# Graph attention layer with layer norms and feed-forward networks over nodes

A Trainium2 kernel in raw Bass, and a series of changes to it. Each change is traced through the code, then its result is given.

The kernel works on units of 256 rows: node units first, then edge units. Each step of the pipeline runs different stages for up to five successive units on the sync, vector, scalar, GpSimd and tensor queues. The node steps in `m_body` also carry the edge work in named gaps: gathering rows, norms, scores, exponentials and a running scan into `aT`, which the sync queue later copies into the two `aC` buffers for the product with `Wo`. Many per-unit buffers come in pairs chosen by the parity of the unit, such as `xin`, `res` and `mv`. Order between the queues comes only from semaphores, whose awaited counts are, after the set-up, mostly computed from the unit number.

## The inputs

The reference program's inputs, by name, type and shape:

~~~text
x: float32 [10000, 512]
src: int32 [2500]
dst: int32 [2500]
L0_gnn_Wq: float32 [512, 512]
L0_gnn_Wk: float32 [512, 512]
L0_gnn_Wv: float32 [512, 512]
L0_gnn_Wo: float32 [512, 512]
L0_gnn_ln1_g: float32 [512]
L0_gnn_ln1_b: float32 [512]
L0_gnn_ln2_g: float32 [512]
L0_gnn_ln2_b: float32 [512]
L0_gnn_W1: float32 [512, 32]
L0_gnn_b1: float32 [32]
L0_gnn_W2: float32 [32, 512]
L0_gnn_b2: float32 [512]
L0_ffn_w_up: float32 [32, 512]
L0_ffn_w_down: float32 [512, 32]
~~~

## The kernel

This version passes the check below. Parts that the changes do not touch are left out, as marked.

~~~python
import concourse.bass as bass
from concourse import mybir
from contextlib import ExitStack
def gnn_ffn_kernel(nc, x, src, dst, Wq, Wk, Wv, Wo, ln1_g, ln1_b, ln2_g, ln2_b, W1, b1, W2, b2, w_up, w_down, out):
    F32, F32R, BF16, I32 = mybir.dt.float32, mybir.dt.float32r, mybir.dt.bfloat16, mybir.dt.int32
    ALU, ACT, AX = mybir.AluOpType, mybir.ActivationFunctionType, mybir.AxisListType
    P = 128
    N, D = x.shape
    E = src.shape[0]
    H, FF = 8, W1.shape[1]
    KC = D // P
    ROWS = 2 * P
    NODE_UNITS = -(-N // ROWS)
    LAST_BASE = N - ROWS
    EDGE_UNITS = -(-E // ROWS)
    ETILES = 2 * EDGE_UNITS
    EPAD = EDGE_UNITS * ROWS
    UNITS = NODE_UNITS + EDGE_UNITS
    EPS = 1e-5
    MAGIC = 1.5 * 2.0 ** 23
    NEG = -3.0e38
    SKIP = 1 << 20
    MSTEP0 = 4
    MLEN = 3
    M_ITERS = EDGE_UNITS
    NSTEP0 = MSTEP0 + MLEN * (M_ITERS + 1)
    SET_G = 11
    LO = 32
    HP = LO + H
    F_ITERS = (EDGE_UNITS - 2) // 2
# ... lines 31 to 33 left out
    sb = lambda shape, dt=F32: es.enter_context(nc.sbuf_tensor(f"sb{next(serial)}", shape, dt))
    ps = lambda: es.enter_context(nc.psum_tensor(f"bank{next(serial)}", [P, 512], F32))
    sem = lambda name: es.enter_context(nc.semaphore(name))
    two = lambda shape, dt=F32: [sb(shape, dt), sb(shape, dt)]
    with es:
# ... lines 39 to 87 left out
        TP, FB, SMQ, SMZ, EB = [ps(), ps()], [ps(), ps()], ps(), ps(), [ps(), ps()]
        wo_in, w_in, l_in, qkv_in, blo_in, set_v, set_g, set_pe, set_a = (sem(n) for n in ("wo_in", "w_in", "l_in", "qkv_in", "blo_in", "set_v", "set_g", "set_pe", "set_a"))
        xload = [sem("xload0"), sem("xload1")]
        odone = [sem("odone0"), sem("odone1")]
        sdone = [sem("sdone0"), sem("sdone1")]
        A_bn, A_mv, R_t, R_s = sem("A_bn"), sem("A_mv"), sem("R_t"), sem("R_s")
        xn_s, xg1_s, xb_s, hlo_s, lists_s = (sem(n) for n in ("xn_s", "xg1_s", "xb_s", "hlo_s", "lists_s"))
        xt_pe, xT_s, z_s, hT_s, f_s = (sem(n) for n in ("xt_pe", "xT_s", "z_s", "hT_s", "f_s"))
        s_s, mneg_s, sq2_s, t2_s, r2_s, sg_s = (sem(n) for n in (
            "s_s", "mneg_s", "sq2_s", "t2_s", "r2_s", "sg_s"))
        x1_s, m3neg_s, um_s, sq3_s, t3_s, r3_s = (sem(n) for n in (
            "x1_s", "m3neg_s", "um_s", "sq3_s", "t3_s", "r3_s"))
        F_c, K_s = sem("F_c"), sem("K_s")
        qm_s, xq_pe, xqT_s, up_s = sem("qm_s"), sem("xq_pe"), sem("xqT_s"), sem("up_s")
        G_c, G_d, q2_s, q2_pe, q2T_s, dn_s, res_s = (sem(n) for n in (
            "G_c", "G_d", "q2_s", "q2_pe", "q2T_s", "dn_s", "res_s"))
        egl, eb_s, emv_s, etr_s, er_s, eh_s = (sem(n) for n in ("egl", "eb_s", "emv_s", "etr_s", "er_s", "eh_s"))
        et_pe, hTe_s, qk_pe, kq_s, prod_s, e_pe = (sem(n) for n in ("et_pe", "eT_s", "qk_pe", "kq_s", "prod_s", "e_pe"))
        sm_c, dd_s, wc_s, abh_s, ab_s, v_pe, vS_s, bc_pe, wv_s, sc_s = (sem(n) for n in (
            "sm_c", "dd_s", "wc_s", "abh_s", "ab_s", "v_pe", "vS_s", "bc_pe", "wv_s", "sc_s"))
# ... lines 108 to 111 left out
        def bc_rows(t, n):
            return t[:].unsqueeze(1).broadcast_to([P, n, D])
        def bc_last(t, n):
            return t[:].unsqueeze(2).broadcast_to([P, 2, n])
        def back(q, par, k):
            n = par - k
            return q + n // 2, n % 2
        def num(q, par):
            return 2 * q + par
        def at_least(eng, sm, value):
            if not (isinstance(value, int) and value <= 0):
                eng.wait_ge(sm, value)
        def m_step(h, r, t):
            c = MLEN * r + t
            return MSTEP0 // 2 + MLEN * h + c // 2, c % 2
        def live_at(step):
            return lambda k: 0 <= step - k < UNITS
        always = lambda k: True
        nothing = lambda: None
        @block.sync
        def _(sp):
            col = lambda v: v.rearrange("(k p) -> p k", p=P)
            mat = lambda m: m.rearrange("(k p) f -> p k f", p=P)
            row = lambda v: v.unsqueeze(0)
            def load(q, par, base):
                u = num(q, par)
                at_least(sp, xn_s, 2 * (u - 1))
                at_least(sp, xb_s, u - 1)
                sp.dma_start(xin[par][:], x[base, :].rearrange("(j p) d -> p j d", p=P)).then_inc(xload[par], 16)
            def store(q, par, lo):
                sp.wait_ge(res_s, 2 * num(q, par) + 2)
                for j in range(2):
                    sp.dma_start(out[lo(j), :], res[par][:, j, :]).then_inc(odone[par], 16)
# ... lines 145 to 156 left out
            sp.dma_start(brow, row(ln1_b)).then_inc(w_in, 16)
            sp.wait_ge(set_v, 3)
            full = E // P
            rest = E - full * P
# ... lines 161 to 169 left out
            for t, v in ((wk_sb, Wk), (wq_sb, Wq), (wv_sb, Wv)):
                sp.dma_start(t[:], mat(v)).then_inc(qkv_in, 16)
            sp.wait_ge(set_v, 11)
            sp.dma_start(w2e[3 * FF + 1:, :].bitcast(F32), w2lo[3 * FF:3 * FF + 1, :]).then_inc(blo_in, 16)
            for step in range(MSTEP0):
                q, par = divmod(step + 2, 2)
                load(q, par, rows(q, par))
                if step >= 3:
                    q, par = divmod(step - 3, 2)
                    store(q, par, orow(q, par))
            with sp.Fori(MSTEP0 // 2, NODE_UNITS // 2 - 2) as i:
                for par in range(2):
                    load(i + 1, par, rows(i + 1, par))
                    qs, ps_ = back(i, par, 3)
                    store(qs, ps_, orow(qs, ps_))
            h = NODE_UNITS // 2 - 2
            load(h + 1, 0, rows(h + 1, 0))
            store(*back(h, 0, 3), orow(*back(h, 0, 3)))
            load(h + 1, 1, bass.ds(LAST_BASE, ROWS))
            sp.wait_ge(qk_pe, 4 * M_ITERS)
            sp.dma_start(wo_sb[:], mat(Wo)).then_inc(wo_in, 16)
            sp.wait_ge(sc_s, 4 * M_ITERS + 4)
            def load_aT(k):
                if k > 1:
                    sp.wait_ge(o_pe, 2 * (k - 1))
                sp.dma_start(aC[k % 2], aT[:, :, k * ROWS + 1:(k + 1) * ROWS + 1]).then_inc(aC_s[k % 2], 16)
            load_aT(0)
            load_aT(1)
            for u in range(NODE_UNITS - 6, NODE_UNITS):
                q, par = divmod(u, 2)
                if u > NODE_UNITS - 6:
                    load_aT(u - (NODE_UNITS - 7))
                if u < NODE_UNITS - 1:
                    store(q, par, orow(q, par))
                else:
                    sp.wait_ge(odone[0], 32 * (NODE_UNITS // 2))
                    store(q, par, lambda j: bass.ds(LAST_BASE + j * P, P))
            for k in range(7, EDGE_UNITS):
                load_aT(k)
        @block.vector
        def _(dve):
            V = nc.vector
# ... lines 212 to 223 left out
            def stage_A(q, par):
                dve.wait_ge(xload[par], 16 * q + 16)
                for j in range(2):
                    V.bn_stats(st[par][:, j, :], xin[par][:, j, :]).then_inc(A_bn, 1)
            def aggregate(q, par):
                u = num(q, par)
                for j in range(2):
                    dve.wait_ge(A_bn, 2 * u + 1 + j)
                    dve.nop(nofuse=True)
                    V.bn_aggr(mv[par][:, j, :], st[par][:, j, :]).then_inc(A_mv, 1)
# ... lines 234 to 241 left out
                                           ALU.mult, ALU.add).then_inc(y_s, 1)
                for j in range(2):
                    dve.wait_ge(y_s, 2 * k + 1 + j)
                    V.bn_stats(st[par][:, j, :], y[:, j, :]).then_inc(A_bn, 1)
            def stage_C(q, par, j):
                u = num(q, par)
                if j == 0:
                    dve.wait_ge(xg1_s, u + 1)
                    at_least(dve, sq2_s, 2 * u)
                dve.wait_ge(f_s, 2 * u + 1 + j)
                V.scalar_tensor_tensor(s[:, j, :], FB[j][:], 1.0, xg1[:, j, :], ALU.mult, ALU.add,
                                       accum_out=ssum[par][:, j:j + 1]).then_inc(s_s, 1)
            def s_mean(q, par):
                u = num(q, par)
                dve.wait_ge(s_s, 2 * u + 2)
                V.tensor_scalar(mneg[par][:], ssum[par][:], -1.0 / D, None, ALU.mult).then_inc(mneg_s, 1)
            def stage_D(q, par, j):
                u = num(q, par)
                if j == 0:
                    dve.wait_ge(mneg_s, u + 1)
                    at_least(dve, x1_s, 2 * u)
                V.scalar_tensor_tensor(sg[:, j, :], s[:, j, :], mneg[par][:, j:j + 1], g2_bc[:], ALU.add,
                                       ALU.mult).then_inc(sg_s, 1)
            def stage_E(q, par):
                u = num(q, par)
                dve.wait_ge(sg_s, 2 * u + 2)
                dve.wait_ge(r2_s, u + 1)
                dve.wait_ge(xb_s, u + 1)
                at_least(dve, res_s, 2 * (u - 1))
                for j in range(2):
                    V.scalar_tensor_tensor(x1[par][:, j, :], sg[:, j, :], r2[par][:, j:j + 1], xb[par][:, j, :],
                                           ALU.mult, ALU.add, accum_out=xsum[par][:, j:j + 1]).then_inc(x1_s, 1)
            def x1_mean(q, par):
                u = num(q, par)
                dve.wait_ge(x1_s, 2 * u + 2)
                V.tensor_scalar(m3neg[par][:], xsum[par][:], -1.0 / D, None, ALU.mult).then_inc(m3neg_s, 1)
            def stage_F1(q, par):
                u = num(q, par)
                dve.wait_ge(um_s, 2 * u + 2)
                V.tensor_reduce(am[:], um[:], AX.X, ALU.max, apply_absolute_value=True).then_inc(F_c, 1)
            def stage_F2(q, par, n):
                u = num(q, par)
                dve.wait_ge(F_c, 4 * u + n)
                if n == 1:
                    dve.wait_ge(r3_s, u + 1)
                    V.tensor_tensor(amr[:], am[:], r3[par][:], ALU.mult).then_inc(F_c, 1)
                elif n == 2:
                    V.tensor_scalar(amr[:], amr[:], EPS, None, ALU.max).then_inc(F_c, 1)
# ... lines 290 to 331 left out
            def hidden_low(q, par):
                u = num(q, par)
                dve.wait_ge(hT_s, 2 * u + 2)
                V.tensor_tensor(hTe[par][FF:2 * FF, :], hfull[FF:, :], hTe[par][FF:2 * FF, :].bitcast(F32),
                                ALU.subtract).then_inc(hlo_s, 1)
            def step(q, par, live=always, k=None, edge_result=False, gaps={}):
                gap = lambda name: gaps.get(name, nothing)()
                unit = lambda n: back(q, par, n)
                run = lambda n, stage, *a: stage(*unit(n), *a) if live(n) else None
                if k is None:
                    run(0, stage_A)
                    gap("stats")
                    run(4, stage_H, edge_result)
                    run(0, aggregate)
                else:
                    run(0, stage_A_edge, k)
                    run(0, aggregate)
                    run(4, stage_H, edge_result)
                gap("A")
                run(2, stage_E)
                run(1, hidden_low)
                run(2, x1_mean)
                gap("E")
                for n in (1, 2, 3):
                    run(3, stage_G, n)
                run(1, stage_C, 0)
                run(3, stage_G, 4)
                run(1, stage_C, 1)
                run(3, stage_G, 5)
                run(1, s_mean)
                run(3, stage_G, 6)
                gap("G6")
                run(3, stage_G, 7)
                gap("G7")
                run(3, stage_G, 8)
                run(2, stage_F1)
                gap("F1")
                run(1, stage_D, 0)
                run(2, stage_F2, 1)
                run(1, stage_D, 1)
                for n in (2, 3, 4):
                    run(2, stage_F2, n)
            def edge_stats(i):
                dve.wait_ge(egl, 64 * i + 64)
                for j in range(4):
                    V.bn_stats(est[:, j, :], eg[:, j, :]).then_inc(eb_s, 1)
                for j in range(4):
                    dve.wait_ge(eb_s, 4 * i + 1 + j)
                    dve.nop(nofuse=True)
                    V.bn_aggr(emv[:, j, :], est[:, j, :]).then_inc(emv_s, 1)
# ... lines 382 to 406 left out
            def edge_low(i):
                dve.wait_ge(abh_s, i + 1)
                V.tensor_tensor(ab[LO:, :, :], abf[LO:, :, :], ab[LO:, :, :].bitcast(F32),
                                ALU.subtract).then_inc(ab_s, 1)
            def edge_weigh(i, m):
                dve.wait_ge(vS_s, 2 * i + 1 + m // 2)
                dve.wait_ge(bc_pe, 4 * i + 1 + m)
                V.tensor_tensor(wv[m % 2][:], EB[m % 2][:, 0:ROWS], vS[:, m, :], ALU.mult).then_inc(wv_s, 1)
            def edge_scan(i, m):
                dve.wait_ge(wv_s, 4 * i + 1 + m)
                V.tensor_tensor_scan(aT[:, m, bass.ds(i * ROWS + 1, ROWS)], EB[m % 2][:, ROWS:2 * ROWS], wv[m % 2][:],
                                     aT[:, m, bass.ds(i * ROWS, 1)], ALU.mult, ALU.add).then_inc(sc_s, 1)
# ... lines 419 to 461 left out
            V.tensor_scalar(wu_t, wu_raw, wsr[0:FF, 0:1], MAGIC, ALU.mult, ALU.add)
            V.tensor_scalar(wdf, wdf, wsr[:, 1:2], MAGIC, ALU.mult, ALU.add).then_inc(set_v, 1)
            dve.wait_ge(set_v, 14)
            V.tensor_scalar(wu_t, wu_t, MAGIC, 1.0, ALU.subtract, ALU.min)
            V.tensor_scalar(wdf, wdf, MAGIC, 1.0, ALU.subtract, ALU.min).then_inc(set_v, 1)
            dve.wait_ge(set_v, 15)
            V.tensor_scalar(wu_q[:], wu_t, -1.0, None, ALU.max)
            V.tensor_scalar(wd_q[:, :, 0, :], wd_raw[:], -1.0, None, ALU.max)
            V.tensor_scalar(wd_q[:, :, 1, :], wd_raw[:], -1.0, None, ALU.max).then_inc(set_v, 1)
            for t in range(1, MSTEP0):
                step(*divmod(t, 2), live_at(t), gaps={"A": edge_lists if t == 1 else nothing})
            def m_body(h, r, first=False, last=False):
                i = 2 * h + r
                now = lambda f, *a: nothing if last else lambda: f(i, *a)
                before = lambda f, *a: nothing if first else lambda: f(i - 1, *a)
                seq = lambda *fs: lambda: [f() for f in fs]
                step(*m_step(h, r, 0), gaps={"E": now(edge_stats), "F1": before(edge_exponents)})
                step(*m_step(h, r, 1), gaps={"E": before(edge_weights), "F1": before(edge_low)})
                step(*m_step(h, r, 2), gaps={"stats": before(edge_weigh, 0), "A": before(edge_scan, 0),
                                             "E": seq(before(edge_weigh, 1), before(edge_weigh, 2),
                                                      before(edge_scan, 1), before(edge_scan, 2)),
                                             "G6": before(edge_weigh, 3), "G7": before(edge_scan, 3)})
# ... lines 484 to 492 left out
                step(*divmod(t, 2), k=t - NODE_UNITS)
            with dve.Fori(2, F_ITERS) as i:
                for par in range(2):
                    step(NODE_UNITS // 2 + i, par, k=2 * i + par, edge_result=True)
            for t in range(UNITS - 2, UNITS + 4):
                step(*divmod(t, 2), live_at(t), k=t - NODE_UNITS, edge_result=True)
        @block.scalar
        def _(act):
            A = nc.scalar
            def normalise(q, par, edge):
                u = num(q, par)
                act.wait_ge(R_s, u + 1)
                at_least(act, xg1_s, u)
                at_least(act, xt_pe, 2 * u)
                rows = y if edge else xin[par]
                for j in range(2):
                    A.activation(xn[:, j, :], rows[:, j, :], ACT.Identity, bias=Rm[par][:, j:j + 1],
                                 scale=R[par][:, j:j + 1]).then_inc(xn_s, 1)
            def quantise(q, par):
                u = num(q, par)
                act.wait_ge(K_s, u + 1)
                at_least(act, xq_pe, 2 * u)
                for j in range(2):
                    A.activation(qm[:, j, :], um[:, j, :], ACT.Identity, bias=posmagic[:],
                                 scale=K[par][:, j:j + 1]).then_inc(qm_s, 1)
            def evict_xqT(q, par):
                u = num(q, par)
                at_least(act, up_s, u)
                for b in range(2):
                    act.wait_ge(xq_pe, 2 * u + 1 + b)
                    A.activation(xqT[:, 2 * b:2 * b + 2, :].rearrange("p k r -> p (k r)"), TP[b][:], ACT.Identity,
                                 bias=negmagic[:]).then_inc(xqT_s, 1)
            def square_s(q, par):
                u = num(q, par)
                act.wait_ge(mneg_s, u + 1)
                for j in range(2):
                    A.activation(junk[:, j, :], s[:, j, :], ACT.Square, bias=mneg[par][:, j:j + 1],
                                 accum_out=ss2[par][:, j:j + 1]).then_inc(sq2_s, 1)
            def centre_x1(q, par):
                u = num(q, par)
                act.wait_ge(m3neg_s, u + 1)
                for j in range(2):
                    A.activation(um[:, j, :], x1[par][:, j, :], ACT.Identity,
                                 bias=m3neg[par][:, j:j + 1]).then_inc(um_s, 1)
            def square_x1(q, par):
                act.wait_ge(m3neg_s, num(q, par) + 1)
                for j in range(2):
                    A.activation(junk[:, 2 + j, :], x1[par][:, j, :], ACT.Square, bias=m3neg[par][:, j:j + 1],
                                 accum_out=ss3[par][:, j:j + 1]).then_inc(sq3_s, 1)
            def evict_xT(q, par):
                u = num(q, par)
                at_least(act, z_s, u)
                for b in range(2):
                    act.wait_ge(xt_pe, 2 * u + 1 + b)
                    A.activation(xT[:, 2 * b:2 * b + 2, :].rearrange("p k r -> p (k r)"), TP[b][:],
                                 ACT.Copy).then_inc(xT_s, 1)
            def evict_q2T(q, par):
                act.wait_ge(q2_pe, num(q, par) + 1)
                at_least(act, dn_s, 2 * num(q, par))
                A.activation(q2T[:], SMQ[0:2 * FF, 64:64 + P // 2].bitcast(BF16), ACT.Copy).then_inc(q2T_s, 1)
            def relu(q, par):
                u = num(q, par)
                act.wait_ge(z_s, u + 1)
                at_least(act, f_s, 2 * (u - 1))
                at_least(act, hlo_s, u)
                A.activation(hTe[par][0:3 * FF, :], SMZ[0:3 * FF, 0:ROWS], ACT.Relu, bias=c1_col[:]).then_inc(hT_s, 1)
                A.activation(hfull[FF:, :], SMZ[FF:2 * FF, 0:ROWS], ACT.Relu, bias=c1_col[FF:2 * FF]).then_inc(hT_s, 1)
            def step(q, par, live=always, edge=False, gaps={}):
                gap = lambda name: gaps.get(name, nothing)()
                run = lambda n, stage, *a: stage(*back(q, par, n), *a) if live(n) else None
                gap("start")
                run(1, relu)
                gap("relu")
                run(3, evict_xqT)
                run(0, normalise, edge)
                gap("xn")
                run(2, square_x1)
                gap("sq3")
                run(2, centre_x1)
                gap("um")
                run(0, evict_xT)
                gap("xT")
                run(3, evict_q2T)
                gap("q2T")
                run(1, square_s)
                gap("sq2")
                run(2, quantise)
                gap("qm")
            def edge_norm(i):
                act.wait_ge(er_s, i + 1)
                for j in range(4):
                    A.activation(eg[:, j, :], eg[:, j, :], ACT.Identity, bias=erm[:, j:j + 1],
                                 scale=er[:, j:j + 1]).then_inc(eh_s, 1)
            def edge_hT(i, r):
                act.wait_ge(et_pe, 4 * i + 1 + r)
                A.activation(hT[:, r // 2, 2 * (r % 2):2 * (r % 2) + 2, :].rearrange("p k r -> p (k r)"),
                             EB[r % 2][:], ACT.Copy).then_inc(hTe_s, 1)
            def edge_kq(i, m):
                act.wait_ge(qk_pe, 4 * i + 1 + m)
                at_least(act, prod_s, 4 * i - 1 + m)
                A.activation(kq[m % 2][:].rearrange("p s r -> p (s r)"), EB[m % 2][:], ACT.Copy).then_inc(kq_s, 1)
            def edge_v(i, r):
                act.wait_ge(v_pe, 2 * i + 1 + r)
                A.activation(vS[:, 2 * r:2 * r + 2, :].rearrange("p k r -> p (k r)"), EB[r][:],
                             ACT.Copy).then_inc(vS_s, 1)
            def edge_exp(i):
                act.wait_ge(dd_s, 2 * i + 2)
                A.activation(wc[:].rearrange("p s r -> p (s r)"), dd[:].rearrange("p s r -> p (s r)"), ACT.Exp,
                             scale=float(D // H) ** -0.5).then_inc(wc_s, 1)
            def edge_high(i):
                act.wait_ge(sm_c, 5 * i + 5)
                at_least(act, bc_pe, 4 * i)
                A.activation(ab[:].rearrange("p s r -> p (s r)"), abf[:].rearrange("p s r -> p (s r)"),
                             ACT.Copy).then_inc(abh_s, 1)
            def weights():
                act.wait_ge(set_pe, 2)
                A.activation(wupT[:].rearrange("p k f -> p (k f)"), TP[0][:, 0:KC * FF // 2].bitcast(BF16), ACT.Copy)
                A.activation(wdT[:], TP[1][0:2 * FF, 0:D // 2].bitcast(BF16), ACT.Copy).then_inc(set_a, 1)
            for t in range(MSTEP0):
                step(*divmod(t, 2), live_at(t), gaps={"xn": weights if t == 0 else nothing})
            def m_body(h, r, first=False, last=False):
                i = 2 * h + r
                now = lambda f, *a: nothing if last else lambda: f(i, *a)
                before = lambda f, *a: nothing if first else lambda: f(i - 1, *a)
                seq = lambda *fs: lambda: [f() for f in fs]
                step(*m_step(h, r, 0), gaps={"start": before(edge_kq, 3), "um": before(edge_v, 0), "xT": now(edge_norm),
                                             "sq2": before(edge_v, 1), "qm": before(edge_exp)})
                step(*m_step(h, r, 1), gaps={"relu": seq(now(edge_hT, 0), now(edge_hT, 1)),
                                             "xn": seq(now(edge_hT, 2), now(edge_hT, 3)), "sq3": before(edge_high),
                                             "q2T": now(edge_kq, 0), "qm": now(edge_kq, 1)})
                step(*m_step(h, r, 2), gaps={"xT": now(edge_kq, 2)})
# ... lines 624 to 626 left out
                m_body(h, 0)
                m_body(h, 1)
            m_body(M_ITERS // 2, 0, last=True)
            for t in range(NSTEP0, NODE_UNITS):
                step(*divmod(t, 2))
            with act.Fori(NODE_UNITS // 2, UNITS // 2) as i:
                for par in range(2):
                    step(i, par, edge=True)
            for t in range(UNITS, UNITS + 3):
                step(*divmod(t, 2), live_at(t))
        @block.gpsimd
        def _(pool):
            G = nc.gpsimd
            G.memset(ident[:], 0.0)
            G.memset(headsel[:], 0.0)
            for t in hexp:
                G.memset(t, 1.0)
            G.memset(posmagic[:], MAGIC).then_inc(set_g, 1)
            done = iter(range(1, SET_G))
            def select(t, compare_op, fill, base, pattern, channel_multiplier):
                pool.wait_ge(set_g, next(done))
                G.affine_select(out=t, in_=t, compare_op=compare_op, fill=fill, base=base, pattern=pattern,
                                channel_multiplier=channel_multiplier).then_inc(set_g, 1)
            select(ident[:], ALU.not_equal, 1.0, 0, [[-1, P]], 1)
            half = P // 2
            for r in range(2):
                for c in (0, LO):
                    select(headsel[r * half:(r + 1) * half, :, c:c + H], ALU.not_equal, 1.0, -r, [[-2, KC], [1, H]], 0)
            for c, t in enumerate(hexp):
                select(t, ALU.is_ge, 0.0, half * c * LO, [[P, KC], [1, P]], -half)
                select(t, ALU.is_ge, 0.0, half - 1 - half * c * LO, [[-P, KC], [-1, P]], half)
            pool.wait_ge(set_g, next(done))
            G.tensor_copy(ident_bf[:], ident[:]).then_inc(set_g, 1)
            def rows_scale(q, par, node):
                u = num(q, par)
                pool.wait_ge(A_mv, 2 * u + 2)
                pool.nop(nofuse=True)
                if node:
                    G.tensor_scalar(tR[:], mv[par][:, :, 1], 1.0 + EPS, EPS * EPS, ALU.mult, ALU.add).then_inc(R_t, 1)
                else:
                    G.tensor_scalar(tR[:], mv[par][:, :, 1], 1.0, EPS, ALU.mult, ALU.add).then_inc(R_t, 1)
                G.tensor_scalar(mvn[:], mv[par][:, :, 0], -1.0, 0.0, ALU.mult, ALU.add)
                pool.wait_ge(R_t, 2 * u + 1)
                G.tensor_tensor(R[par][:], tR[:], neghalf[:, 0:2], ALU.pow).then_inc(R_t, 1)
                pool.wait_ge(R_t, 2 * u + 2)
                G.tensor_tensor(Rm[par][:], mvn[:], R[par][:], ALU.mult).then_inc(R_s, 1)
            def add_b(q, par, rows):
                u = num(q, par)
                at_least(pool, x1_s, 2 * (u - 1))
                G.tensor_tensor(xb[par][:], rows[par][:], bc_rows(bln2_bc, 2), ALU.add).then_inc(xb_s, 1)
            def s_scale(q, par):
                u = num(q, par)
                pool.wait_ge(sq2_s, 2 * u + 2)
                pool.nop(nofuse=True)
                G.tensor_scalar(t2[:], ss2[par][:], 1.0 / D, EPS, ALU.mult, ALU.add).then_inc(t2_s, 1)
                pool.wait_ge(t2_s, u + 1)
                G.tensor_tensor(r2[par][:], t2[:], neghalf[:, 0:2], ALU.pow).then_inc(r2_s, 1)
            def gain1(q, par):
                u = num(q, par)
                pool.wait_ge(xn_s, 2 * u + 2)
                at_least(pool, s_s, 2 * u)
                G.tensor_tensor(xg1[:], xn[:], bc_rows(g1_bc, 2), ALU.mult).then_inc(xg1_s, 1)
            def x1_scale(q, par):
                u = num(q, par)
                pool.wait_ge(sq3_s, 2 * u + 2)
                pool.nop(nofuse=True)
                G.tensor_scalar(t3[:], ss3[par][:], 1.0 / D, EPS, ALU.mult, ALU.add).then_inc(t3_s, 1)
                pool.wait_ge(t3_s, u + 1)
                G.tensor_tensor(r3[par][:], t3[:], neghalf[:, 0:2], ALU.pow).then_inc(r3_s, 1)
            def step(q, par, live=always, k=None, gaps={}):
                gap = lambda name: gaps.get(name, nothing)()
                run = lambda n, stage, *a: stage(*back(q, par, n), *a) if live(n) else None
                gap("start")
                run(1, gain1)
                run(2, s_scale)
                run(0, rows_scale, k is None)
                gap("R")
                run(1, add_b, xin if k is None or k == 0 else xg)
                gap("b")
                run(2, x1_scale)
                gap("r3")
            def gather_edges(i):
                at_least(pool, et_pe, 4 * i)
                G.tensor_copy(eidx[:, 0:2], src_i[:, bass.ds(2 * i, 2)])
                G.tensor_copy(eidx[:, 2:4], gdst_i[:, bass.ds(2 * i, 2)]).then_inc(eidx_s, 1)
                pool.wait_ge(eidx_s, i + 1)
                pool.nop(nofuse=True)
                for t in range(4):
                    G.indirect_dma_start(eg[:, t, :], None, x[:, :],
                                         bass.IndirectOffsetOnAxis(ap=eidx[:, t:t + 1], axis=0)).then_inc(egl, 16)
            def edge_scale(i):
                pool.wait_ge(emv_s, 4 * i + 4)
                pool.nop(nofuse=True)
# ... lines 720 to 725 left out
                G.tensor_tensor(erm[:], emn[:], er[:], ALU.mult).then_inc(er_s, 1)
            def edge_prod(i, m):
                pool.wait_ge(kq_s, 4 * i + 1 + m)
                at_least(pool, e_pe, i)
                G.tensor_tensor(prod[:, m, :], kq[m % 2][:, 0, :], kq[m % 2][:, 1, :], ALU.mult).then_inc(prod_s, 1)
            def gather_dst(par, k):
                G.tensor_copy(gidx[par][:], gdst_i[:, bass.ds(2 * k, 2)]).then_inc(gidx_s, 1)
                pool.wait_ge(gidx_s, k + 1)
                pool.nop(nofuse=True)
                for j in range(2):
                    G.indirect_dma_start(xg[par][:, j, :], None, x[:, :],
                                         bass.IndirectOffsetOnAxis(ap=gidx[par][:, j:j + 1], axis=0)
                                         ).then_inc(xgl[par], 16)
            def scatter(h, par):
                k = 2 * h + par
                pool.wait_ge(res_s, 2 * (NODE_UNITS + k) + 2)
                at_least(pool, sdone[1 - par], 32 * (h + par))
                G.tensor_copy(sidx[par][:], sct_i[:, bass.ds(2 * k, 2)]).then_inc(sidx_s, 1)
                pool.wait_ge(sidx_s, k + 1)
                pool.nop(nofuse=True)
                for j in range(2):
                    G.indirect_dma_start(out[:, :], bass.IndirectOffsetOnAxis(ap=sidx[par][:, j:j + 1], axis=0),
                                         res_e[par][:, j, :], None, bounds_check=N - 1,
                                         oob_is_err=False).then_inc(sdone[par], 16)
            pool.wait_ge(set_v, 4)
            step(0, 0, live_at(0))
            pool.wait_ge(set_v, 16)
            for t in range(1, MSTEP0):
                step(*divmod(t, 2), live_at(t))
            pool.wait_ge(lists_s, 3)
            gather_edges(0)
            def m_body(h, r, first=False, last=False, more=True):
                i = 2 * h + r
                now = lambda f, *a: nothing if last else lambda: f(i, *a)
                before = lambda f, *a: nothing if first else lambda: f(i - 1, *a)
                seq = lambda *fs: lambda: [f() for f in fs]
                step(*m_step(h, r, 0), gaps={"R": before(edge_prod, 2), "b": before(edge_prod, 3)})
                step(*m_step(h, r, 1), gaps={"start": now(edge_scale), "r3": now(edge_prod, 0)})
                step(*m_step(h, r, 2), gaps={"r3": seq((lambda: gather_edges(i + 1)) if more else nothing,
                                                       now(edge_prod, 1))})
            m_body(0, 0, first=True)
            m_body(0, 1)
            with pool.Fori(1, M_ITERS // 2 - 1) as h:
                m_body(h, 0)
                m_body(h, 1)
            m_body(M_ITERS // 2 - 1, 0)
            m_body(M_ITERS // 2 - 1, 1, more=False)
# ... lines 773 to 778 left out
            NH = NODE_UNITS // 2
            for k in range(EDGE_UNITS + 4):
                h, par = divmod(k, 2)
                def write():
                    if k == 4:
                        pool.wait_ge(odone[0], 32 * (NODE_UNITS // 2))
                        pool.wait_ge(odone[1], 32 * (NODE_UNITS // 2))
                    if k >= 4:
                        scatter(h - 2, par)
                def gather():
                    if 1 <= k < EDGE_UNITS - 1:
                        pool.wait_ge(xb_s, NODE_UNITS + k)
                        gather_dst(1 - par, k + 1)
# ... lines 792 to 795 left out
        def _(pe):
            T = nc.tensor
            pe.wait_ge(set_g, SET_G)
            pe.wait_ge(set_v, 9)
            T.matmul(SMQ[:, 0:2], ones[:], wsum[:], start=True, stop=True)
            for c in range(3):
                for k in range(KC):
                    last = T.matmul(SMZ[c * FF:(c + 1) * FF, 0:1], w1_sb[:, k, :], bln1_col[:, k:k + 1], start=(k == 0),
                                    stop=(k == KC - 1))
            last.then_inc(set_pe, 1)
            pe.wait_ge(set_v, 16)
            for k in range(KC):
                T.transpose(TP[0][:, k * FF // 2:(k + 1) * FF // 2].bitcast(BF16), wu_q[:, k * P:(k + 1) * P],
                            ident_bf[0:FF, 0:FF])
            for k in range(KC):
                last = T.transpose(TP[1][0:2 * FF, k * P // 2:(k + 1) * P // 2].bitcast(BF16),
                                   wd_q[:, k, :, :].rearrange("p a f -> p (a f)"), ident_bf[:])
            last.then_inc(set_pe, 1)
            pe.wait_ge(set_a, 1)
            pe.wait_ge(blo_in, 16)
            def transpose_rows(rows, count):
                for b in range(2):
                    yield b
                    for kk in range(2):
                        k = 2 * b + kk
                        for j in range(2):
                            last = T.transpose(TP[b][:, kk * ROWS + j * P:kk * ROWS + (j + 1) * P],
                                               rows[:, j, k * P:(k + 1) * P], ident[:])
                    last.then_inc(count, 1)
            def transpose_xq(q, par):
                u = num(q, par)
                pe.wait_ge(qm_s, 2 * u + 2)
                for b in transpose_rows(qm, xq_pe):
                    pe.wait_ge(xT_s, 2 * min_unit(u + 2) + 1 + b)
            def up(q, par):
                u = num(q, par)
                pe.wait_ge(xqT_s, 2 * u + 2)
# ... lines 833 to 846 left out
            def transpose_q2(q, par):
                u = num(q, par)
                pe.wait_ge(q2_s, u + 1)
                pe.nop(nofuse=True)
                T.transpose(SMQ[0:2 * FF, 64:64 + P // 2].bitcast(BF16), q2[:].rearrange("p j f -> p (j f)"),
                            ident_bf[:]).then_inc(q2_pe, 1)
# ... lines 853 to 862 left out
            def down(q, par):
                u = num(q, par)
                pe.wait_ge(q2T_s, u + 1)
                pe.wait_ge(s_s, 2 * min_unit(u + 2) + 2)
                for j in range(2):
                    T.matmul(FB[j][:], q2T[j * FF:(j + 1) * FF, :], wdT[j * FF:(j + 1) * FF, :], start=True,
                             stop=True).then_inc(dn_s, 1)
# ... lines 870 to 878 left out
            def min_unit(u):
                return min(u, UNITS - 1) if isinstance(u, int) else u
            def step(q, par, live=always, scores=None, gaps={}):
                gap = lambda name: gaps.get(name, nothing)()
                run = lambda n, stage, *a: stage(*back(q, par, n), *a) if live(n) else None
                run(1, hidden, scores)
                gap("z")
                run(3, transpose_xq)
                gap("xqT")
                run(3, up)
                gap("up")
                run(1, ffn, live(4))
                gap("f")
                run(0, transpose_x, live(3))
                gap("xT")
                run(3, transpose_q2)
                gap("q2T")
                run(3, down)
                gap("down")
# ... lines 898 to 922 left out
            def edge_scores(g, q, par):
                pe.wait_ge(prod_s, 4 * g + 4)
                pe.wait_ge(hT_s, 2 * num(q, par))
                for m in range(KC):
                    last = T.matmul(SMZ[0:HP, 0:ROWS], headsel[:, m, :], prod[:, m, :], start=(m == 0), stop=(m == KC - 1))
                last.then_inc(e_pe, 1)
# ... lines 929 to 947 left out
            def edge_output(h, par, j):
                k = num(h, par)
                if j == 0:
                    pe.wait_ge(aC_s[par], 16 * h + 16)
                at_least(pe, y_s, 2 * (k - 1) + 1 + j)
                for c in range(KC):
                    last = T.matmul(EB[j][:], aC[par][:, c, j * P:(j + 1) * P], wo_sb[:, c, :], start=(c == 0),
                                    stop=(c == KC - 1))
                last.then_inc(o_pe, 1)
            def output_gaps(h, par):
                return {"xqT": lambda: edge_output(h, par, 0), "xT": lambda: edge_output(h, par, 1)}
            for t in range(MSTEP0):
                step(*divmod(t, 2), live_at(t))
            def m_body(h, r, first=False, last=False):
                i = 2 * h + r
                now = lambda f, *a: nothing if last else lambda: f(i, *a)
                before = lambda f, *a: nothing if first else lambda: f(i - 1, *a)
                seq = lambda *fs: lambda: [f() for f in fs]
                step(*m_step(h, r, 0), gaps={"xqT": before(edge_v, 0), "xT": before(edge_scores, *m_step(h, r, 0)),
                                             "q2T": before(edge_v, 1)})
                step(*m_step(h, r, 1), scores=None if first else i - 1, gaps={
                    "z": seq(now(edge_transpose, 0), now(edge_transpose, 1)),
                    "xqT": seq(now(edge_transpose, 2), now(edge_transpose, 3)),
                    "xT": now(edge_qk, 0, first), "q2T": now(edge_qk, 1, first),
                    "down": before(edge_broadcast, 0, last)})
                step(*m_step(h, r, 2), gaps={
                    "xqT": before(edge_broadcast, 1, last), "up": before(edge_broadcast, 2, last),
                    "f": before(edge_broadcast, 3, last), "xT": now(edge_qk, 2, first), "q2T": now(edge_qk, 3, first)})
            m_body(0, 0, first=True)
            m_body(0, 1)
            with pe.Fori(1, M_ITERS // 2) as h:
                m_body(h, 0)
                m_body(h, 1)
            m_body(M_ITERS // 2, 0, last=True)
            for t in range(NSTEP0, NODE_UNITS - 1):
                step(*divmod(t, 2))
            pe.wait_ge(wo_in, 16)
            NH = NODE_UNITS // 2
            step(NH - 1, 1, gaps=output_gaps(0, 0))
            with pe.Fori(0, F_ITERS) as i:
                for par in range(2):
                    step(NH + i, par, gaps=output_gaps(i + par, 1 - par))
            step(NH + F_ITERS, 0, gaps=output_gaps(F_ITERS, 1))
            for t in range(UNITS - 1, UNITS + 3):
                step(*divmod(t, 2), live_at(t))
_INS = ['x', 'src', 'dst', 'L0_gnn_Wq', 'L0_gnn_Wk', 'L0_gnn_Wv', 'L0_gnn_Wo', 'L0_gnn_ln1_g', 'L0_gnn_ln1_b',
        'L0_gnn_ln2_g', 'L0_gnn_ln2_b', 'L0_gnn_W1', 'L0_gnn_b1', 'L0_gnn_W2', 'L0_gnn_b2', 'L0_ffn_w_up',
        'L0_ffn_w_down']
def kernel(**inputs):
# ... lines 997 to 1002 left out
    for name in _INS:
        a = _np.ascontiguousarray(inputs[name])
        arrays[f"in_{name}_dram"] = a
        args.append(nc.dram_tensor(f"in_{name}_dram", a.shape, _mybir.dt.from_np(a.dtype), kind="ExternalInput").ap())
    args.append(nc.dram_tensor("out_dram", inputs['x'].shape, _mybir.dt.from_np(_np.dtype('float32')),
# ... lines 1008 to 1012 left out
~~~

## The check

Each version is built for the chip and then run in the instruction-level simulator with its race detector on. The run must end, and the outputs must be finite and agree with the reference within bounds. A version can fail by a data race (a PSUM bank conflict among them), a semaphore race, a deadlock, NaN or inf, wrong values, a read of memory that it has not written, or a refusal by the build. The simulator fills memory that was never written with NaN and refuses most reads of bytes that still belong to an earlier tile.

## Change 1, to the kernel above

~~~diff
--- before.py
+++ after.py
@@ -184,8 +184,6 @@
                     store(qs, ps_, orow(qs, ps_))
             h = NODE_UNITS // 2 - 2
             load(h + 1, 0, rows(h + 1, 0))
-            store(*back(h, 0, 3), orow(*back(h, 0, 3)))
-            load(h + 1, 1, bass.ds(LAST_BASE, ROWS))
             sp.wait_ge(qk_pe, 4 * M_ITERS)
             sp.dma_start(wo_sb[:], mat(Wo)).then_inc(wo_in, 16)
             sp.wait_ge(sc_s, 4 * M_ITERS + 4)
@@ -195,6 +193,8 @@
                 sp.dma_start(aC[k % 2], aT[:, :, k * ROWS + 1:(k + 1) * ROWS + 1]).then_inc(aC_s[k % 2], 16)
             load_aT(0)
             load_aT(1)
+            store(*back(h, 0, 3), orow(*back(h, 0, 3)))
+            load(h + 1, 1, bass.ds(LAST_BASE, ROWS))
             for u in range(NODE_UNITS - 6, NODE_UNITS):
                 q, par = divmod(u, 2)
                 if u > NODE_UNITS - 6:
@@ -812,7 +812,6 @@
                                    wd_q[:, k, :, :].rearrange("p a f -> p (a f)"), ident_bf[:])
             last.then_inc(set_pe, 1)
             pe.wait_ge(set_a, 1)
-            pe.wait_ge(blo_in, 16)
             def transpose_rows(rows, count):
                 for b in range(2):
                     yield b
@@ -957,7 +956,7 @@
             def output_gaps(h, par):
                 return {"xqT": lambda: edge_output(h, par, 0), "xT": lambda: edge_output(h, par, 1)}
             for t in range(MSTEP0):
-                step(*divmod(t, 2), live_at(t))
+                step(*divmod(t, 2), live_at(t), gaps={"up": (lambda: pe.wait_ge(blo_in, 16)) if t == 1 else nothing})
             def m_body(h, r, first=False, last=False):
                 i = 2 * h + r
                 now = lambda f, *a: nothing if last else lambda: f(i, *a)
@@ -981,9 +980,8 @@
             m_body(M_ITERS // 2, 0, last=True)
             for t in range(NSTEP0, NODE_UNITS - 1):
                 step(*divmod(t, 2))
-            pe.wait_ge(wo_in, 16)
             NH = NODE_UNITS // 2
-            step(NH - 1, 1, gaps=output_gaps(0, 0))
+            step(NH - 1, 1, gaps=dict(output_gaps(0, 0), z=lambda: pe.wait_ge(wo_in, 16)))
             with pe.Fori(0, F_ITERS) as i:
                 for par in range(2):
                     step(NH + i, par, gaps=output_gaps(i + par, 1 - par))
~~~

The sync queue now stores one node unit and loads the last one after the `Wo` load and the first two `aC` loads, and the tensor queue waits for `blo_in` and `wo_in` later, inside steps. Two things are to be checked: whether `qk_pe` and `sc_s` reach their awaited counts without the postponed store and load, and whether each moved wait still precedes the first read of `w2e` and `wo_sb`.

`h` is `NODE_UNITS // 2 - 2`, so the moved store serves unit `NODE_UNITS - 7` and the moved load unit `NODE_UNITS - 1`. `edge_kq` awaits four `qk_pe` counts per edge unit, and `edge_scan` raises `sc_s` four times per edge unit; the four further counts of the `sc_s` wait come from lines left out. The last `m_body` has i equal to `M_ITERS`, makes the scans of `M_ITERS - 1` and ends with step `NSTEP0 - 1`. The tensor queue still runs `range(NSTEP0, NODE_UNITS - 1)` and then unit `NODE_UNITS - 1`, so no `m_body` step takes the moved load's rows. The freed slot `res[1]` is next wanted by unit `NODE_UNITS - 5`, whose last vector stage stands in step `NODE_UNITS - 1`. Both counts are reached.

In step 0 `live_at(0)` switches `run(1, ffn, live(4))` off. In step 1 `gap("up")` precedes that line, and the product with `w2e` needs `hTe`, which `relu` writes after `hidden`. `edge_output` reads `wo_sb`, first in the `xqT` gap of `step(NH - 1, 1)`, and `gap("z")` precedes it. Each wait comes before its first read.

Verdict: it passes the check.

Result: the version passed the check.

## Change 2, on top of change 1

~~~diff
--- before.py
+++ after.py
@@ -499,6 +499,9 @@
         @block.scalar
         def _(act):
             A = nc.scalar
+            act.wait_ge(set_pe, 2)
+            A.activation(wupT[:].rearrange("p k f -> p (k f)"), TP[0][:, 0:KC * FF // 2].bitcast(BF16), ACT.Copy)
+            A.activation(wdT[:], TP[1][0:2 * FF, 0:D // 2].bitcast(BF16), ACT.Copy).then_inc(set_a, 1)
             def normalise(q, par, edge):
                 u = num(q, par)
                 act.wait_ge(R_s, u + 1)
@@ -604,12 +607,9 @@
                 at_least(act, bc_pe, 4 * i)
                 A.activation(ab[:].rearrange("p s r -> p (s r)"), abf[:].rearrange("p s r -> p (s r)"),
                              ACT.Copy).then_inc(abh_s, 1)
-            def weights():
-                act.wait_ge(set_pe, 2)
-                A.activation(wupT[:].rearrange("p k f -> p (k f)"), TP[0][:, 0:KC * FF // 2].bitcast(BF16), ACT.Copy)
-                A.activation(wdT[:], TP[1][0:2 * FF, 0:D // 2].bitcast(BF16), ACT.Copy).then_inc(set_a, 1)
+            act.wait_ge(set_v, 16)
             for t in range(MSTEP0):
-                step(*divmod(t, 2), live_at(t), gaps={"xn": weights if t == 0 else nothing})
+                step(*divmod(t, 2), live_at(t))
             def m_body(h, r, first=False, last=False):
                 i = 2 * h + r
                 now = lambda f, *a: nothing if last else lambda: f(i, *a)
~~~

The two copies into `wupT` and `wdT` move from the first step's `xn` gap to the start of the scalar queue, and a wait for `set_v` at 16 precedes the steps. Two things are to be checked: whether `set_pe` reaches 2 and `set_v` reaches 16 without any scalar step having run, and whether both copies finish reading `TP` before `transpose_x` overwrites it.

The tensor queue raises `set_pe` to 2 ahead of its first step, after waits for `set_g` at `SET_G` and `set_v` at 9 and 16. The printed vector lines that lift `set_v` to 16 wait on `set_v` itself and turn `wu_raw` and `wd_raw` into `wu_q` and `wd_q`, weight data. In the version it starts from, the scalar queue met this same `set_pe` wait with only `normalise` of unit 0 behind it. The rows `xn` that it makes go to `gain1`, behind the GpSimd wait for `set_v` at 16, and to tensor transposes, behind `set_a`. Its `xn_s` also frees sync loads from unit 2 on, which follow the set-up loads on that queue. So `set_pe` reaches 2 with no scalar step run. The added `set_v` wait is already met then, because the tensor queue passed 16 before raising `set_pe`.

The copy into `wupT` reads `TP[0]` and the copy into `wdT` reads `TP[1]`. The second raises `set_a` on completion, and the scalar queue is strict FIFO, so the first is ahead of it. `pe.wait_ge(set_a, 1)` stands before every tensor step. `transpose_x` therefore finds both banks read.

Verdict: it passes the check.

Result: the version passed the check.

## Change 3, on top of change 1

~~~diff
--- before.py
+++ after.py
@@ -95,6 +95,7 @@
         xt_pe, xT_s, z_s, hT_s, f_s = (sem(n) for n in ("xt_pe", "xT_s", "z_s", "hT_s", "f_s"))
         s_s, mneg_s, sq2_s, t2_s, r2_s, sg_s = (sem(n) for n in (
             "s_s", "mneg_s", "sq2_s", "t2_s", "r2_s", "sg_s"))
+        sgc_s = sem("sgc_s")
         x1_s, m3neg_s, um_s, sq3_s, t3_s, r3_s = (sem(n) for n in (
             "x1_s", "m3neg_s", "um_s", "sq3_s", "t3_s", "r3_s"))
         F_c, K_s = sem("F_c"), sem("K_s")
@@ -248,6 +249,7 @@
                 if j == 0:
                     dve.wait_ge(xg1_s, u + 1)
                     at_least(dve, sq2_s, 2 * u)
+                    at_least(dve, sg_s, 2 * u)
                 dve.wait_ge(f_s, 2 * u + 1 + j)
                 V.scalar_tensor_tensor(s[:, j, :], FB[j][:], 1.0, xg1[:, j, :], ALU.mult, ALU.add,
                                        accum_out=ssum[par][:, j:j + 1]).then_inc(s_s, 1)
@@ -368,7 +370,8 @@
                 gap("F1")
                 run(1, stage_D, 0)
                 run(2, stage_F2, 1)
-                run(1, stage_D, 1)
+                if k is not None:
+                    run(1, stage_D, 1)
                 for n in (2, 3, 4):
                     run(2, stage_F2, n)
             def edge_stats(i):
@@ -534,6 +537,11 @@
                 for j in range(2):
                     A.activation(um[:, j, :], x1[par][:, j, :], ACT.Identity,
                                  bias=m3neg[par][:, j:j + 1]).then_inc(um_s, 1)
+            def centre_s(q, par):
+                u = num(q, par)
+                act.wait_ge(mneg_s, u + 1)
+                at_least(act, x1_s, 2 * u)
+                A.activation(sg[:, 1, :], s[:, 1, :], ACT.Identity, bias=mneg[par][:, 1:2]).then_inc(sgc_s, 1)
             def square_x1(q, par):
                 act.wait_ge(m3neg_s, num(q, par) + 1)
                 for j in range(2):
@@ -574,6 +582,8 @@
                 gap("xT")
                 run(3, evict_q2T)
                 gap("q2T")
+                if not edge:
+                    run(1, centre_s)
                 run(1, square_s)
                 gap("sq2")
                 run(2, quantise)
@@ -686,6 +696,9 @@
                 pool.wait_ge(xn_s, 2 * u + 2)
                 at_least(pool, s_s, 2 * u)
                 G.tensor_tensor(xg1[:], xn[:], bc_rows(g1_bc, 2), ALU.mult).then_inc(xg1_s, 1)
+            def gain2(q, par):
+                pool.wait_ge(sgc_s, num(q, par) + 1)
+                G.tensor_tensor(sg[:, 1, :], sg[:, 1, :], g2_bc[:], ALU.mult).then_inc(sg_s, 1)
             def x1_scale(q, par):
                 u = num(q, par)
                 pool.wait_ge(sq3_s, 2 * u + 2)
@@ -696,7 +709,6 @@
             def step(q, par, live=always, k=None, gaps={}):
                 gap = lambda name: gaps.get(name, nothing)()
                 run = lambda n, stage, *a: stage(*back(q, par, n), *a) if live(n) else None
-                gap("start")
                 run(1, gain1)
                 run(2, s_scale)
                 run(0, rows_scale, k is None)
@@ -704,6 +716,9 @@
                 run(1, add_b, xin if k is None or k == 0 else xg)
                 gap("b")
                 run(2, x1_scale)
+                gap("x1")
+                if k is None:
+                    run(1, gain2)
                 gap("r3")
             def gather_edges(i):
                 at_least(pool, et_pe, 4 * i)
@@ -759,8 +774,9 @@
                 now = lambda f, *a: nothing if last else lambda: f(i, *a)
                 before = lambda f, *a: nothing if first else lambda: f(i - 1, *a)
                 seq = lambda *fs: lambda: [f() for f in fs]
-                step(*m_step(h, r, 0), gaps={"R": before(edge_prod, 2), "b": before(edge_prod, 3)})
-                step(*m_step(h, r, 1), gaps={"start": now(edge_scale), "r3": now(edge_prod, 0)})
+                step(*m_step(h, r, 0), gaps={"R": before(edge_prod, 2), "b": before(edge_prod, 3),
+                                             "x1": now(edge_scale)})
+                step(*m_step(h, r, 1), gaps={"r3": now(edge_prod, 0)})
                 step(*m_step(h, r, 2), gaps={"r3": seq((lambda: gather_edges(i + 1)) if more else nothing,
                                                        now(edge_prod, 1))})
             m_body(0, 0, first=True)
~~~

For node steps the second half of `stage_D` is split into `centre_s` on the scalar engine and `gain2` on GpSimd, and `edge_scale` moves one step earlier. Two things are to be checked: whether the waits of `edge_scale` and `gain2` can be met in their new queue positions, and whether exactly one path writes `sg[:, 1, :]` for every unit, the last ones included.

In the first step of an `m_body`, the scalar queue runs `edge_norm` in gap `xT`, ahead of `centre_s`. `edge_norm` needs `er_s` from `edge_scale`, which now stands in gap `x1`, ahead of `gain2`. `edge_scale` waits for `emv_s` at `4 * i + 4`, raised by `edge_stats` in the vector gap `E` of that step, right behind the `x1_mean` that `x1_scale` already needs. `gain2` then gets `sgc_s` from `centre_s`. Both waits can be met.

The vector queue runs `stage_D` for j = 1 where `k is not None`; the scalar queue runs `centre_s` where `not edge`. The scalar tail calls `step(*divmod(t, 2), live_at(t))`, so `edge` is False. At t = `UNITS`, one step back is unit `UNITS - 1`, which is live, and `centre_s` writes `sg[:, 1, :]`. The vector loop over `range(UNITS - 2, UNITS + 4)` passes `k` = `EDGE_UNITS` there, so `stage_D` writes the same half. Both are released by `mneg_s` at u + 1 and `x1_s` at 2 * u, and neither awaits the other. The two writes race.

Verdict: it fails with a data race.

Result: the version failed with a data race.

~~~text
RaceCondition: Single-core race (core 0)
WRITE(sb49) without proper synchronization with prior op WRITE(sb49) which is Activation instruction #1036, but this WRITE is only synchronized with Activation instructions through #1034.
Prior Instruction I-4419 : ACT Activation wait:S[x1_s]>=98 out=[dt.float32@sb49_set+512:[[1024, 128], [1, 512]]] in=[dt.float32@sb48_set+512:[[1024, 128], [1, 512]], dt.float32@sb73_set+1:[[2, 128], [1, 1]], 1, 0] func=ActivationFunctionType.Identity  update:S[sgc_s]++1
[cut]
~~~

## Change 4, to the kernel above

~~~diff
--- before.py
+++ after.py
@@ -95,6 +95,7 @@
         xt_pe, xT_s, z_s, hT_s, f_s = (sem(n) for n in ("xt_pe", "xT_s", "z_s", "hT_s", "f_s"))
         s_s, mneg_s, sq2_s, t2_s, r2_s, sg_s = (sem(n) for n in (
             "s_s", "mneg_s", "sq2_s", "t2_s", "r2_s", "sg_s"))
+        sgc_s = sem("sgc_s")
         x1_s, m3neg_s, um_s, sq3_s, t3_s, r3_s = (sem(n) for n in (
             "x1_s", "m3neg_s", "um_s", "sq3_s", "t3_s", "r3_s"))
         F_c, K_s = sem("F_c"), sem("K_s")
@@ -184,8 +185,6 @@
                     store(qs, ps_, orow(qs, ps_))
             h = NODE_UNITS // 2 - 2
             load(h + 1, 0, rows(h + 1, 0))
-            store(*back(h, 0, 3), orow(*back(h, 0, 3)))
-            load(h + 1, 1, bass.ds(LAST_BASE, ROWS))
             sp.wait_ge(qk_pe, 4 * M_ITERS)
             sp.dma_start(wo_sb[:], mat(Wo)).then_inc(wo_in, 16)
             sp.wait_ge(sc_s, 4 * M_ITERS + 4)
@@ -195,6 +194,8 @@
                 sp.dma_start(aC[k % 2], aT[:, :, k * ROWS + 1:(k + 1) * ROWS + 1]).then_inc(aC_s[k % 2], 16)
             load_aT(0)
             load_aT(1)
+            store(*back(h, 0, 3), orow(*back(h, 0, 3)))
+            load(h + 1, 1, bass.ds(LAST_BASE, ROWS))
             for u in range(NODE_UNITS - 6, NODE_UNITS):
                 q, par = divmod(u, 2)
                 if u > NODE_UNITS - 6:
@@ -248,6 +249,7 @@
                 if j == 0:
                     dve.wait_ge(xg1_s, u + 1)
                     at_least(dve, sq2_s, 2 * u)
+                    at_least(dve, sg_s, 2 * u)
                 dve.wait_ge(f_s, 2 * u + 1 + j)
                 V.scalar_tensor_tensor(s[:, j, :], FB[j][:], 1.0, xg1[:, j, :], ALU.mult, ALU.add,
                                        accum_out=ssum[par][:, j:j + 1]).then_inc(s_s, 1)
@@ -368,7 +370,8 @@
                 gap("F1")
                 run(1, stage_D, 0)
                 run(2, stage_F2, 1)
-                run(1, stage_D, 1)
+                if k is not None:
+                    run(1, stage_D, 1)
                 for n in (2, 3, 4):
                     run(2, stage_F2, n)
             def edge_stats(i):
@@ -534,6 +537,11 @@
                 for j in range(2):
                     A.activation(um[:, j, :], x1[par][:, j, :], ACT.Identity,
                                  bias=m3neg[par][:, j:j + 1]).then_inc(um_s, 1)
+            def centre_s(q, par):
+                u = num(q, par)
+                act.wait_ge(mneg_s, u + 1)
+                at_least(act, x1_s, 2 * u)
+                A.activation(sg[:, 1, :], s[:, 1, :], ACT.Identity, bias=mneg[par][:, 1:2]).then_inc(sgc_s, 1)
             def square_x1(q, par):
                 act.wait_ge(m3neg_s, num(q, par) + 1)
                 for j in range(2):
@@ -574,6 +582,8 @@
                 gap("xT")
                 run(3, evict_q2T)
                 gap("q2T")
+                if not edge:
+                    run(1, centre_s)
                 run(1, square_s)
                 gap("sq2")
                 run(2, quantise)
@@ -633,7 +643,7 @@
                 for par in range(2):
                     step(i, par, edge=True)
             for t in range(UNITS, UNITS + 3):
-                step(*divmod(t, 2), live_at(t))
+                step(*divmod(t, 2), live_at(t), edge=True)
         @block.gpsimd
         def _(pool):
             G = nc.gpsimd
@@ -686,6 +696,9 @@
                 pool.wait_ge(xn_s, 2 * u + 2)
                 at_least(pool, s_s, 2 * u)
                 G.tensor_tensor(xg1[:], xn[:], bc_rows(g1_bc, 2), ALU.mult).then_inc(xg1_s, 1)
+            def gain2(q, par):
+                pool.wait_ge(sgc_s, num(q, par) + 1)
+                G.tensor_tensor(sg[:, 1, :], sg[:, 1, :], g2_bc[:], ALU.mult).then_inc(sg_s, 1)
             def x1_scale(q, par):
                 u = num(q, par)
                 pool.wait_ge(sq3_s, 2 * u + 2)
@@ -696,7 +709,6 @@
             def step(q, par, live=always, k=None, gaps={}):
                 gap = lambda name: gaps.get(name, nothing)()
                 run = lambda n, stage, *a: stage(*back(q, par, n), *a) if live(n) else None
-                gap("start")
                 run(1, gain1)
                 run(2, s_scale)
                 run(0, rows_scale, k is None)
@@ -704,6 +716,9 @@
                 run(1, add_b, xin if k is None or k == 0 else xg)
                 gap("b")
                 run(2, x1_scale)
+                gap("x1")
+                if k is None:
+                    run(1, gain2)
                 gap("r3")
             def gather_edges(i):
                 at_least(pool, et_pe, 4 * i)
@@ -759,8 +774,9 @@
                 now = lambda f, *a: nothing if last else lambda: f(i, *a)
                 before = lambda f, *a: nothing if first else lambda: f(i - 1, *a)
                 seq = lambda *fs: lambda: [f() for f in fs]
-                step(*m_step(h, r, 0), gaps={"R": before(edge_prod, 2), "b": before(edge_prod, 3)})
-                step(*m_step(h, r, 1), gaps={"start": now(edge_scale), "r3": now(edge_prod, 0)})
+                step(*m_step(h, r, 0), gaps={"R": before(edge_prod, 2), "b": before(edge_prod, 3),
+                                             "x1": now(edge_scale)})
+                step(*m_step(h, r, 1), gaps={"r3": now(edge_prod, 0)})
                 step(*m_step(h, r, 2), gaps={"r3": seq((lambda: gather_edges(i + 1)) if more else nothing,
                                                        now(edge_prod, 1))})
             m_body(0, 0, first=True)
~~~

Node steps compute the second half of `stage_D` through `centre_s` and `gain2`, tail scalar steps pass `edge=True`, `edge_scale` moves earlier, and the sync queue postpones one store and the last node load. Two things are to be checked: whether all three engines choose the same path for `sg[:, 1, :]` in every step, and whether `qk_pe` and `sc_s` reach their counts without the postponed transfers.

Before step `NODE_UNITS` the scalar queue has `edge` False and runs `centre_s`, GpSimd has `k is None` and runs `gain2`, and the vector queue skips `stage_D` for j = 1. From there on the scalar `Fori` and the tail over `range(UNITS, UNITS + 3)` pass `edge=True`, the vector calls pass `k=t - NODE_UNITS` or `k=2 * i + par`, and GpSimd loops over `k`. At t = `UNITS`, unit `UNITS - 1` is thus written by `stage_D` alone. Each unit adds two to `sg_s`, as `stage_E` awaits. The paths agree.

`edge_norm` precedes `centre_s` on the scalar queue and needs `er_s`. `edge_scale` stands in gap `x1`, ahead of `gain2`, so neither queue blocks the other and the edge work behind `qk_pe` proceeds. The last scans run in step `NSTEP0 - 1`, before `NODE_UNITS - 1`, the unit of the postponed load. The postponed store, unit `NODE_UNITS - 7`, frees `res[1]` for unit `NODE_UNITS - 5`, whose last vector stage is in step `NODE_UNITS - 1`. Both counts arrive without these transfers.

Verdict: it passes the check.

Result: the version passed the check.

## Change 5, on top of change 4

~~~diff
--- before.py
+++ after.py
@@ -828,7 +828,6 @@
                                    wd_q[:, k, :, :].rearrange("p a f -> p (a f)"), ident_bf[:])
             last.then_inc(set_pe, 1)
             pe.wait_ge(set_a, 1)
-            pe.wait_ge(blo_in, 16)
             def transpose_rows(rows, count):
                 for b in range(2):
                     yield b
@@ -973,7 +972,7 @@
             def output_gaps(h, par):
                 return {"xqT": lambda: edge_output(h, par, 0), "xT": lambda: edge_output(h, par, 1)}
             for t in range(MSTEP0):
-                step(*divmod(t, 2), live_at(t))
+                step(*divmod(t, 2), live_at(t), gaps={"up": (lambda: pe.wait_ge(blo_in, 16)) if t == 1 else nothing})
             def m_body(h, r, first=False, last=False):
                 i = 2 * h + r
                 now = lambda f, *a: nothing if last else lambda: f(i, *a)
@@ -997,9 +996,8 @@
             m_body(M_ITERS // 2, 0, last=True)
             for t in range(NSTEP0, NODE_UNITS - 1):
                 step(*divmod(t, 2))
-            pe.wait_ge(wo_in, 16)
             NH = NODE_UNITS // 2
-            step(NH - 1, 1, gaps=output_gaps(0, 0))
+            step(NH - 1, 1, gaps=dict(output_gaps(0, 0), z=lambda: pe.wait_ge(wo_in, 16)))
             with pe.Fori(0, F_ITERS) as i:
                 for par in range(2):
                     step(NH + i, par, gaps=output_gaps(i + par, 1 - par))
~~~

The tensor queue's wait for `blo_in` moves into the `up` gap of the second step, and its wait for `wo_in` moves into the `z` gap of `step(NH - 1, 1)`. Two things are to be checked: whether no matmul reads the last row of `w2e` before the moved `blo_in` wait, and whether every `edge_output` that reads `wo_sb` comes after the moved `wo_in` wait.

The product with `w2e` takes `hTe`, which `relu` fills after `z_s` reports `hidden` of the same unit. In step 0 `live_at(0)` evaluates 0 <= -1 for one step back, so neither `hidden` nor `ffn` runs. In step 1 the tensor queue runs `hidden` for unit 0, then meets `gap("up")` and its wait for `blo_in` at 16, and only then `run(1, ffn, live(4))`. The DMA into `w2e[3 * FF + 1:, :]` adds that 16. It needs `set_v` at 11, and the tensor queue has passed 16 by then. In the version it starts from, this wait is met with no tensor step run, so it can be met here. The last row is ordered before its first read.

`dict(output_gaps(0, 0), z=...)` keeps the `xqT` and `xT` entries and adds `z`. In `step` the `z` gap follows `hidden` and precedes `gap("xqT")`, where the first `edge_output` reads `wo_sb`. All further `edge_output` calls come later on the same queue. The `Wo` load awaits `qk_pe` from the `m_body` steps, which are behind. This place holds too.

Verdict: it passes the check.

Result: the version passed the check.

## Change 6, to the kernel above

~~~diff
--- before.py
+++ after.py
@@ -184,8 +184,6 @@
                     store(qs, ps_, orow(qs, ps_))
             h = NODE_UNITS // 2 - 2
             load(h + 1, 0, rows(h + 1, 0))
-            store(*back(h, 0, 3), orow(*back(h, 0, 3)))
-            load(h + 1, 1, bass.ds(LAST_BASE, ROWS))
             sp.wait_ge(qk_pe, 4 * M_ITERS)
             sp.dma_start(wo_sb[:], mat(Wo)).then_inc(wo_in, 16)
             sp.wait_ge(sc_s, 4 * M_ITERS + 4)
@@ -195,6 +193,8 @@
                 sp.dma_start(aC[k % 2], aT[:, :, k * ROWS + 1:(k + 1) * ROWS + 1]).then_inc(aC_s[k % 2], 16)
             load_aT(0)
             load_aT(1)
+            store(*back(h, 0, 3), orow(*back(h, 0, 3)))
+            load(h + 1, 1, bass.ds(LAST_BASE, ROWS))
             for u in range(NODE_UNITS - 6, NODE_UNITS):
                 q, par = divmod(u, 2)
                 if u > NODE_UNITS - 6:
@@ -812,7 +812,6 @@
                                    wd_q[:, k, :, :].rearrange("p a f -> p (a f)"), ident_bf[:])
             last.then_inc(set_pe, 1)
             pe.wait_ge(set_a, 1)
-            pe.wait_ge(blo_in, 16)
             def transpose_rows(rows, count):
                 for b in range(2):
                     yield b
~~~

The sync queue postpones one store and the last node load until after the `Wo` load and the first two `aC` loads, and the tensor queue's wait for `blo_in` is removed. Two things are to be checked: whether `qk_pe` and `sc_s` reach their awaited counts without the postponed transfers, and whether the DMA into the last row of `w2e` is ordered before the first matmul that reads it.

The postponed store serves unit `NODE_UNITS - 7` and the postponed load unit `NODE_UNITS - 1`. The last `m_body` step is `NSTEP0 - 1`, and the tensor queue runs `range(NSTEP0, NODE_UNITS - 1)` after it, so `m_body` never takes unit `NODE_UNITS - 1`. The freed `res[1]` is next wanted by unit `NODE_UNITS - 5`, finished in step `NODE_UNITS - 1`. `qk_pe` and `sc_s` reach their counts.

The sync queue fills `w2e[3 * FF + 1:, :]` with a DMA that adds 16 to `blo_in`, issued once `set_v` is 11. The removed line was the tensor queue's wait for it. What stays ahead of the steps is `set_g`, `set_v` at 9 and 16, and `set_a`, which count engine instructions. A `set_v` of 16 lets the DMA issue and says nothing of its landing. The Trainium skill, page "DMA: Bandwidth & Descriptors", says that only the full 16 on its semaphore means that all data has landed. `ffn` of unit 0 runs in step 1, and `hT_s` and `hlo_s` speak for `hTe`, not for `w2e`. Its matmul reads the last row unordered with the DMA's write: a data race.

Verdict: it fails with a data race.

Result: the version failed with a data race.

~~~text
RaceCondition: Single-core race (core 0)
READ(sb16) without proper synchronization with prior op WRITE(sb16) that updates blo_in to 16, but this READ only waited on blo_in >= 0. The prior op is SDMA packets on HWDGE queue of SP (qSPDynamicHW) engines 0,1,2,3,4,5,6,7,8,9,10,11,12,13,14,15 (#28 on engine 0).
Prior Instruction I-82 :  SP DMACopy wait:S[set_v]>=11 out=[dt.float32@sb16_set+49664:[[512, 1], [32, 16], [1, 32]]] in=[dt.float32@sb49_set+98816:[[1024, 1], [32, 16], [1, 32]]] queue=qSPDynamicHW mode=Copy oob_is_err=True cce_op=AluOpType.bypass single_packet=False ant_dge_precooked=False  update:S[blo_in]+=16
[cut]
~~~
